# DLRM tower: pair products regrouped into nine blocks of three features, with their evacuation and layer 2 split between ScalarE and VectorE

A Trainium2 kernel in raw Bass, reviewed for correctness before it was run.

## The reference

~~~python
import numpy as np
import jax
import jax.numpy as jnp
def _softmax(x, axis=-1):
    return jax.nn.softmax(x, axis=axis)
def _gelu(x):
    return jax.nn.gelu(x, approximate=True)
def _silu(x):
    return jax.nn.silu(x)
def _sigmoid(x):
    return jax.nn.sigmoid(x)
def _layernorm(x, axis=-1, eps=1e-05):
    m = jnp.mean(x, axis=axis, keepdims=True)
    v = jnp.var(x, axis=axis, keepdims=True)
    return (x - m) / jnp.sqrt(v + eps)
def _scatter_add(tgt, idx, src, axis=0):
    return tgt.at[idx].add(src)
def _segment_sum(src, seg, n):
    return jax.ops.segment_sum(src, seg, n)
kernel_name = 'mk_dlrm_tower_d1_rec_r8_dd72c4'
def setup_inputs(seed: int=0):
    np.random.seed(seed)
    _w = jnp.asarray
    def _rec_inputs():
        import jax
        import jax.numpy as jnp
        _tk = jax.random.key(seed)
        ids = jnp.stack([jax.random.randint(jax.random.fold_in(_tk, 200 + f), (512,), 0, v, jnp.int32) for f, v in enumerate([125000, 1000, 1000, 1250, 1250, 1000, 1000, 12500, 12500, 1250, 1000, 1000, 1250, 1250, 1000, 12500, 1250, 1250, 12500, 1000, 12500, 1250, 12500, 1250, 12500, 1000])], axis=1)
        tbl_0 = 0.05 * jax.random.normal(jax.random.fold_in(_tk, 500 + 0), (125000, 128), jnp.float32)
        tbl_1 = 0.05 * jax.random.normal(jax.random.fold_in(_tk, 500 + 1), (1000, 128), jnp.float32)
        tbl_2 = 0.05 * jax.random.normal(jax.random.fold_in(_tk, 500 + 2), (1000, 128), jnp.float32)
        tbl_3 = 0.05 * jax.random.normal(jax.random.fold_in(_tk, 500 + 3), (1250, 128), jnp.float32)
        tbl_4 = 0.05 * jax.random.normal(jax.random.fold_in(_tk, 500 + 4), (1250, 128), jnp.float32)
        tbl_5 = 0.05 * jax.random.normal(jax.random.fold_in(_tk, 500 + 5), (1000, 128), jnp.float32)
        tbl_6 = 0.05 * jax.random.normal(jax.random.fold_in(_tk, 500 + 6), (1000, 128), jnp.float32)
        tbl_7 = 0.05 * jax.random.normal(jax.random.fold_in(_tk, 500 + 7), (12500, 128), jnp.float32)
        tbl_8 = 0.05 * jax.random.normal(jax.random.fold_in(_tk, 500 + 8), (12500, 128), jnp.float32)
        tbl_9 = 0.05 * jax.random.normal(jax.random.fold_in(_tk, 500 + 9), (1250, 128), jnp.float32)
        tbl_10 = 0.05 * jax.random.normal(jax.random.fold_in(_tk, 500 + 10), (1000, 128), jnp.float32)
        tbl_11 = 0.05 * jax.random.normal(jax.random.fold_in(_tk, 500 + 11), (1000, 128), jnp.float32)
        tbl_12 = 0.05 * jax.random.normal(jax.random.fold_in(_tk, 500 + 12), (1250, 128), jnp.float32)
        tbl_13 = 0.05 * jax.random.normal(jax.random.fold_in(_tk, 500 + 13), (1250, 128), jnp.float32)
        tbl_14 = 0.05 * jax.random.normal(jax.random.fold_in(_tk, 500 + 14), (1000, 128), jnp.float32)
        tbl_15 = 0.05 * jax.random.normal(jax.random.fold_in(_tk, 500 + 15), (12500, 128), jnp.float32)
        tbl_16 = 0.05 * jax.random.normal(jax.random.fold_in(_tk, 500 + 16), (1250, 128), jnp.float32)
        tbl_17 = 0.05 * jax.random.normal(jax.random.fold_in(_tk, 500 + 17), (1250, 128), jnp.float32)
        tbl_18 = 0.05 * jax.random.normal(jax.random.fold_in(_tk, 500 + 18), (12500, 128), jnp.float32)
        tbl_19 = 0.05 * jax.random.normal(jax.random.fold_in(_tk, 500 + 19), (1000, 128), jnp.float32)
        tbl_20 = 0.05 * jax.random.normal(jax.random.fold_in(_tk, 500 + 20), (12500, 128), jnp.float32)
        tbl_21 = 0.05 * jax.random.normal(jax.random.fold_in(_tk, 500 + 21), (1250, 128), jnp.float32)
        tbl_22 = 0.05 * jax.random.normal(jax.random.fold_in(_tk, 500 + 22), (12500, 128), jnp.float32)
        tbl_23 = 0.05 * jax.random.normal(jax.random.fold_in(_tk, 500 + 23), (1250, 128), jnp.float32)
        tbl_24 = 0.05 * jax.random.normal(jax.random.fold_in(_tk, 500 + 24), (12500, 128), jnp.float32)
        tbl_25 = 0.05 * jax.random.normal(jax.random.fold_in(_tk, 500 + 25), (1000, 128), jnp.float32)
        _rk = jax.random.fold_in(_tk, 7)
        r_dense_x = -0.000514642 + 1.00011 * jax.random.normal(jax.random.fold_in(_rk, 101), (512, 128), jnp.float32)
        W_top1 = 0.0456912 * jax.random.normal(jax.random.fold_in(_tk, 801), (479, 512), jnp.float32)
        W_top2 = 0.0441942 * jax.random.normal(jax.random.fold_in(_tk, 802), (512, 256), jnp.float32)
        W_top3 = 0.0625 * jax.random.normal(jax.random.fold_in(_tk, 803), (256, 1), jnp.float32)
        b_top1 = jnp.zeros((512,), jnp.float32)
        b_top2 = jnp.zeros((256,), jnp.float32)
        return (r_dense_x, ids, tbl_0, tbl_1, tbl_2, tbl_3, tbl_4, tbl_5, tbl_6, tbl_7, tbl_8, tbl_9, tbl_10, tbl_11, tbl_12, tbl_13, tbl_14, tbl_15, tbl_16, tbl_17, tbl_18, tbl_19, tbl_20, tbl_21, tbl_22, tbl_23, tbl_24, tbl_25, W_top1, b_top1, W_top2, b_top2, W_top3)
    r_dense_x, ids, tbl_0, tbl_1, tbl_2, tbl_3, tbl_4, tbl_5, tbl_6, tbl_7, tbl_8, tbl_9, tbl_10, tbl_11, tbl_12, tbl_13, tbl_14, tbl_15, tbl_16, tbl_17, tbl_18, tbl_19, tbl_20, tbl_21, tbl_22, tbl_23, tbl_24, tbl_25, W_top1, b_top1, W_top2, b_top2, W_top3 = _rec_inputs()
    def _L0_rec_setup():
        import jax, jax.numpy as jnp
        import numpy as np
        F = 26
        D = 128
        B = 2048
        _TRIU_I, _TRIU_J = np.triu_indices(F + 1, k=1)
        _TRIU_I = jnp.asarray(_TRIU_I)
        _TRIU_J = jnp.asarray(_TRIU_J)
        key = jax.random.key(seed)
        k1, k2 = jax.random.split(key)
        sparse_x = jax.random.normal(k1, (B, F, D), dtype=jnp.float32)
        dense_x = jax.random.normal(k2, (B, D), dtype=jnp.float32)
        return {'sparse_x': sparse_x, 'dense_x': dense_x}
    _L0_rec_all = _L0_rec_setup()
    _L0_rec_in = {k: v for k, v in _L0_rec_all.items() if k in ()}
    del _L0_rec_all
    return {'r_dense_x': r_dense_x, 'ids': ids, 'tbl_0': tbl_0, 'tbl_1': tbl_1, 'tbl_2': tbl_2, 'tbl_3': tbl_3, 'tbl_4': tbl_4, 'tbl_5': tbl_5, 'tbl_6': tbl_6, 'tbl_7': tbl_7, 'tbl_8': tbl_8, 'tbl_9': tbl_9, 'tbl_10': tbl_10, 'tbl_11': tbl_11, 'tbl_12': tbl_12, 'tbl_13': tbl_13, 'tbl_14': tbl_14, 'tbl_15': tbl_15, 'tbl_16': tbl_16, 'tbl_17': tbl_17, 'tbl_18': tbl_18, 'tbl_19': tbl_19, 'tbl_20': tbl_20, 'tbl_21': tbl_21, 'tbl_22': tbl_22, 'tbl_23': tbl_23, 'tbl_24': tbl_24, 'tbl_25': tbl_25, 'W_top1': W_top1, 'b_top1': b_top1, 'W_top2': W_top2, 'b_top2': b_top2, 'W_top3': W_top3}
def reference(r_dense_x, ids, tbl_0, tbl_1, tbl_2, tbl_3, tbl_4, tbl_5, tbl_6, tbl_7, tbl_8, tbl_9, tbl_10, tbl_11, tbl_12, tbl_13, tbl_14, tbl_15, tbl_16, tbl_17, tbl_18, tbl_19, tbl_20, tbl_21, tbl_22, tbl_23, tbl_24, tbl_25, W_top1, b_top1, W_top2, b_top2, W_top3):
    import jax
    import jax.numpy as jnp
    def _L0_rec_ref(sparse_x, dense_x):
        import jax, jax.numpy as jnp
        import numpy as np
        F = 26
        D = 128
        B = 2048
        _TRIU_I, _TRIU_J = np.triu_indices(F + 1, k=1)
        _TRIU_I = jnp.asarray(_TRIU_I)
        _TRIU_J = jnp.asarray(_TRIU_J)
        combined = jnp.concatenate([sparse_x, dense_x[:, None, :]], axis=1)
        interact = jnp.einsum('bfd,bgd->bfg', combined, combined)
        return interact[:, _TRIU_I, _TRIU_J]
    e = jnp.stack([tbl_0[ids[:, 0]], tbl_1[ids[:, 1]], tbl_2[ids[:, 2]], tbl_3[ids[:, 3]], tbl_4[ids[:, 4]], tbl_5[ids[:, 5]], tbl_6[ids[:, 6]], tbl_7[ids[:, 7]], tbl_8[ids[:, 8]], tbl_9[ids[:, 9]], tbl_10[ids[:, 10]], tbl_11[ids[:, 11]], tbl_12[ids[:, 12]], tbl_13[ids[:, 13]], tbl_14[ids[:, 14]], tbl_15[ids[:, 15]], tbl_16[ids[:, 16]], tbl_17[ids[:, 17]], tbl_18[ids[:, 18]], tbl_19[ids[:, 19]], tbl_20[ids[:, 20]], tbl_21[ids[:, 21]], tbl_22[ids[:, 22]], tbl_23[ids[:, 23]], tbl_24[ids[:, 24]], tbl_25[ids[:, 25]]], axis=1)
    z = _L0_rec_ref(e, r_dense_x)
    z = z.reshape(z.shape[0], -1)
    h = jnp.concatenate([z, r_dense_x], axis=1)
    h = jnp.maximum(h @ W_top1 + b_top1, 0.0)
    h = jnp.maximum(h @ W_top2 + b_top2, 0.0)
    y = h @ W_top3
    return y
_drawn_inputs = setup_inputs
def setup_inputs(seed=0):
    import zlib
    import numpy as np
    out = dict(_drawn_inputs(seed))
    spreads = {'b_top1': (0.0, 0.1), 'b_top2': (0.0, 0.1)}
    factors = {}
    for name, (base, spread) in spreads.items():
        noise = np.random.default_rng([zlib.crc32(name.encode()), seed]).standard_normal(out[name].shape)
        drawn = base * np.exp(spread * noise) if base else spread * noise
        out[name] = jnp.asarray(drawn.astype(out[name].dtype))
    for name, factor in factors.items():
        out[name] = (out[name] * factor).astype(out[name].dtype)
    return out
~~~

## The kernel before

This version passed the check below.

~~~python
from contextlib import ExitStack
import concourse.bass as bass
from concourse import mybir
F32 = mybir.dt.float32
F32R = mybir.dt.float32r
I32 = mybir.dt.int32
ACT = mybir.ActivationFunctionType
ALU = mybir.AluOpType
P = 128
D = 128
TABLES = 26
DENSE = TABLES
SLOTS = 32
GROUP = P // SLOTS
J = TABLES
JR = 4
JB = -(-J // JR)
FIRSTS = [min(JR * jb + JR, J) for jb in range(JB)]
SLOT0 = [sum(FIRSTS[:jb]) for jb in range(JB)]
NSLOT = sum(FIRSTS)
TURN = 4
BANK = 512
ROWS1 = 1000
LOADS = 3
CH = 8
RP = ROWS1 // CH
RP16 = RP // 15 * 15
SMALL = (1, 2, 5, 6, 10, 11, 14, 19, 25)
FEATURES = [f for f in range(TABLES) if f not in SMALL] + list(SMALL) + [DENSE]
HOT_FROM = (22, 19, 19, 19)
TILES = len(HOT_FROM)
HOT = list(range(TABLES - 1, min(HOT_FROM) - 1, -1))
HOT_TILE = [next(t for t in range(TILES) if HOT_FROM[t] <= f) for f in HOT]
def turns_of(t):
    return [range(f, min(f + TURN, HOT_FROM[t])) for f in range(0, HOT_FROM[t], TURN)]
DOTS, TURN1, TURN2, LAYER1 = range(4)
BEFORE = (
    ("hththththtt", "", "h", "ht"),
    ("tttt", "t", "t", "ttt"),
    ("", "t", "t", "ttt"),
    ("", "", "", ""),
)
HOTS_FIRST = 5
HOTS_AMID = 1
HOTS_AFTER = (1, 0, 0, 0)
def fills():
    turns = [(t, q) for t in range(TILES) for q in range(len(turns_of(t)))]
    number = hot = turn = 0
    out = []
    for places in BEFORE:
        out.append([])
        for place in places:
            out[-1].append([])
            for kind in place:
                out[-1][-1].append((number, hot, None) if kind == "h" else (number, None, turns[turn]))
                hot, turn, number = hot + (kind == "h"), turn + (kind == "t"), number + 1
    assert hot == len(HOT) and turn == len(turns)
    return out
FILLS = fills()
HOT_FILL = [n for tile in FILLS for place in tile for n, hot, _ in place if hot is not None]
COMPLETE = [1 + max(n for tile in FILLS for place in tile for n, hot, turn in place
                    if (hot is not None and HOT_TILE[hot] <= t) or (turn is not None and turn[0] <= t))
            for t in range(TILES)]
def dlrm_tower(nc, ids, hot_ids, row_numbers, tables, dense_t, w1_pairs, w1_dense, b1, w2, b2, w3, eye, out):
    batch = ids.shape[0]
    tiles = batch // P
    assert tiles == TILES
    groups = P // GROUP
    per_bank = BANK // (GROUP * J)
    dot_banks = groups // per_bank
    n1, n2 = w1_dense.shape[1], w2.shape[2]
    m1, m2 = n1 // P, n2 // P
    DOTB = 2
    gather_at = [sum(HOT_FROM[:t]) for t in range(TILES)]
    ctx = ExitStack()
    with ctx:
        def sb(name, shape, dt=F32):
            return ctx.enter_context(nc.sbuf_tensor(name, shape, dt))
        def sem(name):
            return ctx.enter_context(nc.semaphore(name))
        ids_sb = sb("ids_sb", [P, tiles, TABLES], I32)
        rows = sb("rows", [P, sum(HOT_FROM), D])
        table_sb = sb("table_sb", [RP, LOADS, CH * D])
        high = sb("high", [RP, 2, CH * D], F32R)
        low = sb("low", [RP, 2, CH * D], F32R)
        hot_ids_sb = sb("hot_ids_sb", [P, LOADS, batch], I32)
        one_hot = sb("one_hot", [RP, 2, CH, batch], F32R)
        numbers = sb("numbers", [RP, CH])
        columns = sb("columns", [P, tiles, P, SLOTS])
        dots = sb("dots", [P, 2, JB * JR, groups])
        pairs_by_sample = sb("pairs_by_sample", [P, GROUP, NSLOT])
        pairs = sb("pairs", [NSLOT, GROUP, JR, groups])
        h1 = sb("h1", [P, m1, P])
        h2 = sb("h2", [P, m2, P])
        y_sb = sb("y_sb", [1, batch])
        dense_sb = sb("dense_sb", [P, batch])
        eye_sb = sb("eye_sb", [P, P])
        w1p = sb("w1p", [NSLOT, JR, n1])
        w1d = sb("w1d", [P, n1])
        w2_sb = sb("w2_sb", [P, m1, n2])
        w3_sb = sb("w3_sb", [P, m2])
        b1_sb = sb("b1_sb", [P, m1])
        b2_sb = sb("b2_sb", [P, m2])
        fill_ps = ctx.enter_context(nc.psum_tensor("fill_ps", [P, 2, TURN, P], F32))
        dot_ps = ctx.enter_context(nc.psum_tensor("dot_ps", [P, DOTB, BANK], F32))
        mid_ps = ctx.enter_context(nc.psum_tensor("mid_ps", [P, 2, 4, P], F32))
        pairs_ps = ctx.enter_context(nc.psum_tensor("pairs_ps", [P, GROUP, P], F32))
        out_ps = ctx.enter_context(nc.psum_tensor("out_ps", [P, 4, P], F32))
        ids_in = sem("ids_in")
        eye_in = sem("eye_in")
        dense_in = sem("dense_in")
        w1_in = sem("w1_in")
        w2_in = sem("w2_in")
        small_in = sem("small_in")
        gathered = [[sem(f"gathered_{t}_{q}") for q in range(len(turns_of(t)))] for t in range(tiles)]
        table_in = [sem(f"table_in_{n}") for n in range(len(HOT))]
        numbers_in = sem("numbers_in")
        high_set = sem("high_set")
        low_set = sem("low_set")
        one_hot_set = sem("one_hot_set")
        zero_slots = sem("zero_slots")
        zero_dots = sem("zero_dots")
        dense_set = sem("dense_set")
        filled = sem("filled")
        columns_set = sem("columns_set")
        dotted = sem("dotted")
        dots_set_dve = sem("dots_set_dve")
        dots_set_act = sem("dots_set_act")
        dots_turned = sem("dots_turned")
        by_sample = sem("by_sample")
        pairs_turned = sem("pairs_turned")
        pairs_set = sem("pairs_set")
        h1_done = sem("h1_done")
        h1_set = sem("h1_set")
        h2_done = sem("h2_done")
        h2_set = sem("h2_set")
        y_done = sem("y_done")
        y_set = sem("y_set")
        y_out = sem("y_out")
        def diagonal(t, k, dot, s):
            lanes = slice(s * SLOTS, (s + 1) * SLOTS)
            products = dot_ps[lanes, dot % DOTB, 0:per_bank * GROUP * J].rearrange(
                "p (g s j) -> p g s j", s=GROUP, j=J)[:, :, s, :]
            kept = dots[lanes, t % 2, 0:J, k * per_bank:(k + 1) * per_bank].rearrange("p j g -> p g j")
            return kept, products
        block = ctx.enter_context(nc.Block())
        @block.sync
        def _(sp):
            sp.dma_start(ids_sb[:, :, :], ids.rearrange("(t p) f -> p t f", p=P)).then_inc(ids_in, 16)
            def load_table(n):
                if n >= LOADS:
                    sp.wait_ge(low_set, n - LOADS + 1)
                    sp.wait_ge(high_set, n - LOADS + 1)
                    sp.wait_ge(one_hot_set, CH * (n - LOADS + 1))
                sp.dma_start(hot_ids_sb[:, n % LOADS, :], hot_ids[n:n + 1, :].to_broadcast([P, batch])).then_inc(table_in[n], 16)
                table = tables[FEATURES[HOT[n]]].rearrange("(p k) d -> p (k d)", k=CH)
                sp.dma_start(table_sb[0:RP16, n % LOADS, :], table[0:RP16, :]).then_inc(table_in[n], 16)
                sp.dma_start(table_sb[RP16:RP, n % LOADS, :], table[RP16:RP, :]).then_inc(table_in[n], 16)
            sp.dma_start(numbers[:, :], row_numbers).then_inc(numbers_in, 16)
            load_table(0)
            sp.dma_start(eye_sb[:, :], eye).then_inc(eye_in, 16)
            load_table(1)
            sp.dma_start(dense_sb[:, :], dense_t).then_inc(dense_in, 16)
            sp.dma_start(b1_sb[:, :], b1).then_inc(small_in, 16)
            sp.dma_start(b2_sb[:, :], b2).then_inc(small_in, 16)
            sp.dma_start(w3_sb[:, :], w3).then_inc(small_in, 16)
            for n in range(2, len(HOT)):
                load_table(n)
                if 2 <= n < 2 + JR:
                    sp.dma_start(w1p[:, n - 2, :], w1_pairs[:, n - 2, :]).then_inc(w1_in, 16)
            sp.dma_start(w1d[:, :], w1_dense).then_inc(w1_in, 16)
            sp.dma_start(w2_sb[:, :, :], w2).then_inc(w2_in, 16)
            sp.wait_ge(y_set, tiles)
            sp.dma_start(out.rearrange("b a -> a b"), y_sb[:, :]).then_inc(y_out, 16)
            sp.wait_ge(y_out, 16)
        @block.gpsimd
        def _(pool):
            pool.wait_ge(ids_in, 16)
            for t in range(tiles):
                for slot in range(HOT_FROM[t]):
                    f = FEATURES[slot]
                    nc.gpsimd.indirect_dma_start(
                        out=rows[:, gather_at[t] + slot, :], out_offset=None, in_=tables[f],
                        in_offset=bass.IndirectOffsetOnAxis(ap=ids_sb[:, t, f:f + 1], axis=0),
                    ).then_inc(gathered[t][slot // TURN], 16)
        @block.tensor
        def _(pe):
            def fill(t, place):
                for number, hot, turn in FILLS[t][place]:
                    if number >= 2:
                        pe.wait_ge(columns_set, number - 1)
                    bank = fill_ps[:, number % 2, :, :]
                    if hot is None:
                        tile, q = turn
                        slots = turns_of(tile)[q]
                        pe.wait_ge(gathered[tile][q], 16 * len(slots))
                        for c, slot in enumerate(slots):
                            last = nc.tensor.transpose(bank[:, c, :], rows[:, gather_at[tile] + slot, :], eye_sb[:, :])
                    else:
                        first = HOT_TILE[hot]
                        for part, part_set in ((high, high_set), (low, low_set)):
                            pe.wait_ge(part_set, hot + 1)
                            for k in range(CH):
                                if part is high:
                                    pe.wait_ge(one_hot_set, CH * hot + k + 1)
                                last = nc.tensor.matmul(
                                    bank[:, first:, :].rearrange("d t b -> d (t b)"),
                                    part[:, hot % 2, k * D:(k + 1) * D], one_hot[:, hot % 2, k, first * P:],
                                    start=part is high and k == 0, stop=part is low and k == CH - 1)
                    last.then_inc(filled, 1)
            def layer2(t):
                if t == 0:
                    pe.wait_ge(w2_in, 16)
                else:
                    pe.wait_ge(y_set, t)
                for n in range(m2):
                    for m in range(m1):
                        if n == 0:
                            pe.wait_ge(h1_set, m1 * t + m + 1)
                        last = nc.tensor.matmul(out_ps[:, n, :], w2_sb[:, m, n * P:(n + 1) * P], h1[:, m, :],
                                                start=m == 0, stop=m == m1 - 1)
                last.then_inc(h2_done, 1)
            def layer3(t):
                if t == 0:
                    pe.wait_ge(small_in, 48)
                pe.wait_ge(h2_set, m2 * (t + 1))
                for n in range(m2):
                    last = nc.tensor.matmul(out_ps[0:1, m2, :], w3_sb[:, n:n + 1], h2[:, n, :],
                                            start=n == 0, stop=n == m2 - 1)
                last.then_inc(y_done, 1)
            dot = 0
            pe.wait_ge(eye_in, 16)
            for t in range(tiles):
                fill(t, DOTS)
                if t == 0:
                    pe.wait_ge(zero_slots, tiles)
                pe.wait_ge(dense_set, t + 1)
                pe.wait_ge(columns_set, COMPLETE[t])
                for k in range(dot_banks):
                    if dot >= DOTB:
                        pe.wait_ge(dots_set_dve, dot - DOTB + 1)
                        pe.wait_ge(dots_set_act, dot - DOTB + 1)
                    for c in range(per_bank):
                        g = k * per_bank + c
                        group = columns[:, t, g * GROUP:(g + 1) * GROUP, :]
                        last = nc.tensor.matmul(
                            dot_ps[:, dot % DOTB, c * GROUP * J:(c + 1) * GROUP * J],
                            group.rearrange("d s f -> d (s f)"), group[:, :, 1:1 + J],
                            start=True, stop=True)
                    last.then_inc(dotted, 1)
                    dot += 1
                if t:
                    layer2(t - 1)
                fill(t, TURN1)
                if t:
                    pe.wait_ge(h1_set, m1 * t)
                pe.wait_ge(dots_set_dve, dot)
                pe.wait_ge(dots_set_act, dot)
                if t == 0:
                    pe.wait_ge(zero_dots, 1)
                for jb in range(JB):
                    last = nc.tensor.transpose(
                        mid_ps[:, jb // 4, jb % 4, :],
                        dots[:, t % 2, jb * JR:(jb + 1) * JR, :].rearrange("p j g -> p (j g)"), eye_sb[:, :])
                    if jb in (3, JB - 1):
                        last.then_inc(dots_turned, 1)
                if t:
                    layer3(t - 1)
                fill(t, TURN2)
                pe.wait_ge(by_sample, 2 * (t + 1))
                for s in range(GROUP):
                    last = nc.tensor.transpose(pairs_ps[0:NSLOT, s, :], pairs_by_sample[:, s, :], eye_sb[:, :])
                last.then_inc(pairs_turned, 1)
                fill(t, LAYER1)
                if t == 0:
                    pe.wait_ge(w1_in, 16 * (JR + 1))
                dense = dense_sb[:, t * P:(t + 1) * P].rearrange("d (g s) -> d s g", s=GROUP)
                for m in range(m1):
                    hidden = mid_ps[:, m // 2, m % 2, :]
                    nc.tensor.matmul(hidden, w1d[:, m * P:(m + 1) * P], dense, start=True, stop=False)
                    if m == 0:
                        pe.wait_ge(pairs_set, t + 1)
                    for jr in range(JR):
                        last = nc.tensor.matmul(hidden, w1p[:, jr, m * P:(m + 1) * P], pairs[:, :, jr, :],
                                                start=False, stop=jr == JR - 1)
                    if m % 2:
                        last.then_inc(h1_done, 1)
            layer2(tiles - 1)
            layer3(tiles - 1)
        @block.scalar
        def _(act):
            def high_part(n):
                act.wait_ge(table_in[n], 48)
                if n >= 2:
                    act.wait_ge(filled, HOT_FILL[n - 2] + 1)
                nc.scalar.activation(high[:, n % 2, :], table_sb[:, n % LOADS, :], ACT.Copy).then_inc(high_set, 1)
            def fill(t, place):
                for number, hot, turn in FILLS[t][place]:
                    act.wait_ge(filled, number + 1)
                    bank = fill_ps[:, number % 2, :, :]
                    if hot is None:
                        tile, slots = turn[0], turns_of(turn[0])[turn[1]]
                        nc.scalar.activation(
                            columns[:, tile, :, slots.start:slots.stop].rearrange("d b f -> d f b"),
                            bank[:, 0:len(slots), :], ACT.Copy).then_inc(columns_set, 1)
                    else:
                        nc.scalar.activation(columns[:, HOT_TILE[hot]:, :, HOT[hot]], bank[:, HOT_TILE[hot]:, :],
                                             ACT.Copy).then_inc(columns_set, 1)
                        if hot + 2 < len(HOT):
                            high_part(hot + 2)
            high_part(0)
            act.wait_ge(eye_in, 16)
            for t in range(tiles):
                spare = columns[:, t, :, DENSE + 1:SLOTS]
                nc.scalar.activation(spare, eye_sb[:, :, None].to_broadcast(list(spare.shape)), ACT.Copy,
                                     scale=0.0).then_inc(zero_slots, 1)
            high_part(1)
            def second_hidden(t):
                act.wait_ge(h2_done, t + 1)
                if t:
                    act.wait_ge(y_done, t)
                for n in range(m2):
                    nc.scalar.activation(h2[:, n, :], out_ps[:, n, :], ACT.Relu,
                                         bias=b2_sb[:, n:n + 1]).then_inc(h2_set, 1)
            dot = 0
            for t in range(tiles):
                fill(t, DOTS)
                for k in range(dot_banks):
                    act.wait_ge(dotted, dot + 1)
                    if t >= 2 and k == 0:
                        act.wait_ge(dots_turned, 2 * (t - 1))
                    for s in range(GROUP // 2, GROUP):
                        kept, products = diagonal(t, k, dot, s)
                        last = nc.scalar.activation(kept, products, ACT.Copy)
                    last.then_inc(dots_set_act, 1)
                    dot += 1
                if t:
                    second_hidden(t - 1)
                fill(t, TURN1)
                fill(t, TURN2)
                act.wait_ge(pairs_turned, t + 1)
                nc.scalar.activation(pairs.rearrange("p s j g -> p s (j g)"), pairs_ps[0:NSLOT, :, :],
                                     ACT.Copy).then_inc(pairs_set, 1)
                fill(t, LAYER1)
                if t == 0:
                    act.wait_ge(small_in, 48)
                for m in range(m1):
                    if m % 2 == 0:
                        act.wait_ge(h1_done, 2 * t + m // 2 + 1)
                    nc.scalar.activation(h1[:, m, :], mid_ps[:, m // 2, m % 2, :], ACT.Relu,
                                         bias=b1_sb[:, m:m + 1]).then_inc(h1_set, 1)
            second_hidden(tiles - 1)
        @block.vector
        def _(dve):
            def one_hot_chunk(n, k):
                first = HOT_TILE[n] * P
                if k == 0:
                    dve.wait_ge(table_in[n], 48)
                    if n >= 2:
                        dve.wait_ge(filled, HOT_FILL[n - 2] + 1)
                made = nc.vector.tensor_scalar(one_hot[:, n % 2, k, first:], hot_ids_sb[0:RP, n % LOADS, first:],
                                               numbers[:, k:k + 1], None, ALU.is_equal)
                made.then_inc(one_hot_set, 1)
            def low_part(n):
                dve.wait_ge(high_set, n + 1)
                nc.vector.tensor_tensor(low[:, n % 2, :], table_sb[:, n % LOADS, :], high[:, n % 2, :].bitcast(F32),
                                        ALU.subtract).then_inc(low_set, 1)
            def hot_part(n):
                for k in range(CH):
                    one_hot_chunk(n, k)
                low_part(n)
            dve.wait_ge(numbers_in, 16)
            hot_part(0)
            nc.vector.memset(dots[:, :, J:JB * JR, :], 0.0).then_inc(zero_dots, 1)
            dve.wait_ge(dense_in, 16)
            for t in range(tiles):
                nc.vector.tensor_copy(columns[:, t, :, DENSE], dense_sb[:, t * P:(t + 1) * P]).then_inc(dense_set, 1)
            for n in range(1, HOTS_FIRST):
                hot_part(n)
            def outputs(t):
                dve.wait_ge(y_done, t + 1)
                nc.vector.tensor_copy(y_sb[:, t * P:(t + 1) * P].rearrange("p (g s) -> p s g", s=GROUP),
                                      out_ps[0:1, m2, :].rearrange("p (s g) -> p s g", s=GROUP)).then_inc(y_set, 1)
            assert dot_banks == CH
            hot = HOTS_FIRST
            dot = 0
            for t in range(tiles):
                for k in range(dot_banks):
                    dve.wait_ge(dotted, dot + 1)
                    if t >= 2 and k == 0:
                        dve.wait_ge(dots_turned, 2 * (t - 1))
                    for s in range(GROUP // 2):
                        kept, products = diagonal(t, k, dot, s)
                        last = nc.vector.tensor_copy(kept, products)
                    last.then_inc(dots_set_dve, 1)
                    if t == 0 and HOTS_AMID:
                        one_hot_chunk(hot, k)
                    dot += 1
                if t:
                    dve.wait_ge(pairs_turned, t)
                for jb in range(JB):
                    if jb in (0, 4):
                        dve.wait_ge(dots_turned, 2 * t + jb // 4 + 1)
                    last = nc.vector.tensor_copy(
                        pairs_by_sample[:, :, SLOT0[jb]:SLOT0[jb] + FIRSTS[jb]],
                        mid_ps[:, jb // 4, jb % 4, :].rearrange("p (s i) -> p s i", s=GROUP)[:, :, 0:FIRSTS[jb]])
                    if jb in (3, JB - 1):
                        last.then_inc(by_sample, 1)
                if t:
                    outputs(t - 1)
                if t == 0 and HOTS_AMID:
                    low_part(hot)
                    hot += 1
                for _ in range(HOTS_AFTER[t]):
                    hot_part(hot)
                    hot += 1
            outputs(tiles - 1)
def kernel(r_dense_x, ids, W_top1, b_top1, W_top2, b_top2, W_top3, **tables):
    import numpy as np
    import concourse.bacc as bacc
    from concourse.bass_utils import run_bass_kernel_spmd
    W_top1 = np.asarray(W_top1)
    row_of = np.zeros((TABLES + 1, TABLES + 1), np.int64)
    first, second = np.triu_indices(TABLES + 1, k=1)
    row_of[first, second] = row_of[second, first] = np.arange(len(first))
    w1_pairs = np.zeros((NSLOT, JR, W_top1.shape[1]), W_top1.dtype)
    for jb in range(JB):
        for jr in range(JR):
            j = jb * JR + jr
            for i in range(min(j + 1, FIRSTS[jb]) if j < J else 0):
                w1_pairs[SLOT0[jb] + i, jr] = W_top1[row_of[FEATURES[i], FEATURES[j + 1]]]
    def on_partitions(a):
        return np.asarray(a).reshape(-1, P, *np.asarray(a).shape[1:]).swapaxes(0, 1)
    arrays = {f"tbl_{f}": np.asarray(tables[f"tbl_{f}"]) for f in range(TABLES)}
    arrays |= {
        "ids": np.asarray(ids), "hot_ids": np.asarray(ids).T[[FEATURES[f] for f in HOT]],
        "row_numbers": np.arange(ROWS1, dtype=np.float32).reshape(RP, CH), "dense_t": np.asarray(r_dense_x).T, "w1_pairs": w1_pairs,
        "w1_dense": W_top1[len(first):], "b1": on_partitions(b_top1), "w2": on_partitions(W_top2),
        "b2": on_partitions(b_top2), "w3": on_partitions(W_top3)[:, :, 0], "eye": np.eye(P, dtype=np.float32),
    }
    arrays = {f"in_{k}": np.ascontiguousarray(a) for k, a in arrays.items()}
    nc = bacc.Bacc("TRN2", target_bir_lowering=False, num_devices=1)
    ap = {k[3:]: nc.dram_tensor(k, a.shape, mybir.dt.from_np(a.dtype), kind="ExternalInput").ap() for k, a in arrays.items()}
    out = nc.dram_tensor("out_y", (ids.shape[0], 1), F32, kind="ExternalOutput").ap()
    dlrm_tower(nc, ap["ids"], ap["hot_ids"], ap["row_numbers"], [ap[f"tbl_{f}"] for f in range(TABLES)], ap["dense_t"], ap["w1_pairs"],
               ap["w1_dense"], ap["b1"], ap["w2"], ap["b2"], ap["w3"], ap["eye"], out)
    return run_bass_kernel_spmd(nc, [arrays], core_ids=[0]).results[0]["out_y"]
~~~

## The change

The change takes 27 features as the moving side of the pair products and groups them in nine blocks of three. The padded memset disappears, and layer 1 needs three pair matmuls per output block instead of four. The turned blocks are spread over both `mid_ps` banks and the `pairs_ps` bank so that ScalarE and VectorE evacuate them side by side, and layer 2's two halves are divided between the same engines. Column fills now also run in the middle of the dot products. Layer 1's dense matmuls go ahead of the wait for the pairs, and the last tile starts with the previous tile's layers 2 and 3.

~~~diff
--- before.py
+++ after.py
@@ -11,14 +11,15 @@
 TABLES = 26
 DENSE = TABLES
 SLOTS = 32
 GROUP = P // SLOTS
-J = TABLES
-JR = 4
-JB = -(-J // JR)
-FIRSTS = [min(JR * jb + JR, J) for jb in range(JB)]
-SLOT0 = [sum(FIRSTS[:jb]) for jb in range(JB)]
-NSLOT = sum(FIRSTS)
+J = DENSE + 1
+JR = 3
+JB = J // JR
+FIRSTS = [JR * jb + JR - 1 for jb in range(JB)]
+ROW0 = [sum(FIRSTS[:jb]) for jb in range(JB)]
+NROW = sum(FIRSTS)
+TURNED = (range(JB - 1, JB - 5, -1), range(JB - 5, JB - 9, -1), range(JB - 9, -1, -1))
 TURN = 4
 BANK = 512
 ROWS1 = 1000
 LOADS = 3
@@ -32,14 +33,15 @@
 HOT = list(range(TABLES - 1, min(HOT_FROM) - 1, -1))
 HOT_TILE = [next(t for t in range(TILES) if HOT_FROM[t] <= f) for f in HOT]
 def turns_of(t):
     return [range(f, min(f + TURN, HOT_FROM[t])) for f in range(0, HOT_FROM[t], TURN)]
-DOTS, TURN1, TURN2, LAYER1 = range(4)
+DOTS, AMID1, AMID2, TURN1, TURN2, LAYER1 = range(6)
+AMID = {2: AMID1, 5: AMID2}
 BEFORE = (
-    ("hththththtt", "", "h", "ht"),
-    ("tttt", "t", "t", "ttt"),
-    ("", "t", "t", "ttt"),
-    ("", "", "", ""),
+    ("hthththttht", "t", "t", "", "h", "tth"),
+    ("t", "t", "t", "t", "t", "t"),
+    ("", "t", "t", "t", "t", ""),
+    ("t", "", "", "", "", ""),
 )
 HOTS_FIRST = 5
 HOTS_AMID = 1
 HOTS_AFTER = (1, 0, 0, 0)
@@ -69,8 +71,9 @@
     per_bank = BANK // (GROUP * J)
     dot_banks = groups // per_bank
     n1, n2 = w1_dense.shape[1], w2.shape[2]
     m1, m2 = n1 // P, n2 // P
+    assert m2 == 2 and [len(b) for b in TURNED] == [4, 4, 1]
     DOTB = 2
     gather_at = [sum(HOT_FROM[:t]) for t in range(TILES)]
     ctx = ExitStack()
     with ctx:
@@ -86,17 +89,17 @@
         hot_ids_sb = sb("hot_ids_sb", [P, LOADS, batch], I32)
         one_hot = sb("one_hot", [RP, 2, CH, batch], F32R)
         numbers = sb("numbers", [RP, CH])
         columns = sb("columns", [P, tiles, P, SLOTS])
-        dots = sb("dots", [P, 2, JB * JR, groups])
-        pairs_by_sample = sb("pairs_by_sample", [P, GROUP, NSLOT])
-        pairs = sb("pairs", [NSLOT, GROUP, JR, groups])
+        dots = sb("dots", [P, 2, J, groups])
+        pairs_by_sample = sb("pairs_by_sample", [JR * groups, GROUP, NROW])
+        pairs = sb("pairs", [NROW, GROUP, JR, groups])
         h1 = sb("h1", [P, m1, P])
         h2 = sb("h2", [P, m2, P])
         y_sb = sb("y_sb", [1, batch])
         dense_sb = sb("dense_sb", [P, batch])
         eye_sb = sb("eye_sb", [P, P])
-        w1p = sb("w1p", [NSLOT, JR, n1])
+        w1p = sb("w1p", [NROW, JR, n1])
         w1d = sb("w1d", [P, n1])
         w2_sb = sb("w2_sb", [P, m1, n2])
         w3_sb = sb("w3_sb", [P, m2])
         b1_sb = sb("b1_sb", [P, m1])
@@ -118,26 +121,36 @@
         high_set = sem("high_set")
         low_set = sem("low_set")
         one_hot_set = sem("one_hot_set")
         zero_slots = sem("zero_slots")
-        zero_dots = sem("zero_dots")
         dense_set = sem("dense_set")
         filled = sem("filled")
         columns_set = sem("columns_set")
         dotted = sem("dotted")
         dots_set_dve = sem("dots_set_dve")
         dots_set_act = sem("dots_set_act")
         dots_turned = sem("dots_turned")
-        by_sample = sem("by_sample")
+        by_sample_act = sem("by_sample_act")
+        by_sample_dve = sem("by_sample_dve")
         pairs_turned = sem("pairs_turned")
         pairs_set = sem("pairs_set")
         h1_done = sem("h1_done")
         h1_set = sem("h1_set")
         h2_done = sem("h2_done")
-        h2_set = sem("h2_set")
+        h2_set_act = sem("h2_set_act")
+        h2_set_dve = sem("h2_set_dve")
         y_done = sem("y_done")
         y_set = sem("y_set")
         y_out = sem("y_out")
+        def turned_dots(jb):
+            bank = next(n for n, blocks in enumerate(TURNED) if jb in blocks)
+            at = TURNED[bank].index(jb)
+            return pairs_ps[0:JR * groups, at, :] if bank == 2 else mid_ps[0:JR * groups, bank, at, :]
+        def hidden2(n):
+            return (out_ps[:, 0, :], pairs_ps[:, 0, :])[n]
+        def keep_pairs(copy, jb):
+            return copy(pairs_by_sample[:, :, ROW0[jb]:ROW0[jb] + FIRSTS[jb]],
+                        turned_dots(jb).rearrange("p (s i) -> p s i", s=GROUP)[:, :, 0:FIRSTS[jb]])
         def diagonal(t, k, dot, s):
             lanes = slice(s * SLOTS, (s + 1) * SLOTS)
             products = dot_ps[lanes, dot % DOTB, 0:per_bank * GROUP * J].rearrange(
                 "p (g s j) -> p g s j", s=GROUP, j=J)[:, :, s, :]
@@ -216,23 +229,28 @@
                 for n in range(m2):
                     for m in range(m1):
                         if n == 0:
                             pe.wait_ge(h1_set, m1 * t + m + 1)
-                        last = nc.tensor.matmul(out_ps[:, n, :], w2_sb[:, m, n * P:(n + 1) * P], h1[:, m, :],
+                        last = nc.tensor.matmul(hidden2(n), w2_sb[:, m, n * P:(n + 1) * P], h1[:, m, :],
                                                 start=m == 0, stop=m == m1 - 1)
-                last.then_inc(h2_done, 1)
+                    last.then_inc(h2_done, 1)
             def layer3(t):
                 if t == 0:
                     pe.wait_ge(small_in, 48)
-                pe.wait_ge(h2_set, m2 * (t + 1))
+                pe.wait_ge(h2_set_act, t + 1)
+                pe.wait_ge(h2_set_dve, t + 1)
                 for n in range(m2):
                     last = nc.tensor.matmul(out_ps[0:1, m2, :], w3_sb[:, n:n + 1], h2[:, n, :],
                                             start=n == 0, stop=n == m2 - 1)
                 last.then_inc(y_done, 1)
             dot = 0
             pe.wait_ge(eye_in, 16)
             for t in range(tiles):
+                if t == tiles - 1:
+                    layer2(t - 1)
                 fill(t, DOTS)
+                if t == tiles - 1:
+                    layer3(t - 1)
                 if t == 0:
                     pe.wait_ge(zero_slots, tiles)
                 pe.wait_ge(dense_set, t + 1)
                 pe.wait_ge(columns_set, COMPLETE[t])
@@ -244,46 +262,50 @@
                         g = k * per_bank + c
                         group = columns[:, t, g * GROUP:(g + 1) * GROUP, :]
                         last = nc.tensor.matmul(
                             dot_ps[:, dot % DOTB, c * GROUP * J:(c + 1) * GROUP * J],
-                            group.rearrange("d s f -> d (s f)"), group[:, :, 1:1 + J],
+                            group.rearrange("d s f -> d (s f)"), group[:, :, 0:J],
                             start=True, stop=True)
                     last.then_inc(dotted, 1)
                     dot += 1
-                if t:
+                    if k in AMID:
+                        fill(t, AMID[k])
+                if 0 < t < tiles - 1:
                     layer2(t - 1)
                 fill(t, TURN1)
                 if t:
                     pe.wait_ge(h1_set, m1 * t)
+                    pe.wait_ge(h2_set_dve, t)
                 pe.wait_ge(dots_set_dve, dot)
                 pe.wait_ge(dots_set_act, dot)
-                if t == 0:
-                    pe.wait_ge(zero_dots, 1)
-                for jb in range(JB):
-                    last = nc.tensor.transpose(
-                        mid_ps[:, jb // 4, jb % 4, :],
-                        dots[:, t % 2, jb * JR:(jb + 1) * JR, :].rearrange("p j g -> p (j g)"), eye_sb[:, :])
-                    if jb in (3, JB - 1):
-                        last.then_inc(dots_turned, 1)
-                if t:
+                for blocks in TURNED:
+                    for jb in blocks:
+                        last = nc.tensor.transpose(
+                            turned_dots(jb),
+                            dots[:, t % 2, jb * JR:(jb + 1) * JR, :].rearrange("p j g -> p (j g)"), eye_sb[:, :])
+                    last.then_inc(dots_turned, 1)
+                if 0 < t < tiles - 1:
                     layer3(t - 1)
                 fill(t, TURN2)
-                pe.wait_ge(by_sample, 2 * (t + 1))
+                pe.wait_ge(by_sample_act, t + 1)
+                pe.wait_ge(by_sample_dve, t + 1)
                 for s in range(GROUP):
-                    last = nc.tensor.transpose(pairs_ps[0:NSLOT, s, :], pairs_by_sample[:, s, :], eye_sb[:, :])
+                    last = nc.tensor.transpose(pairs_ps[0:NROW, s, 0:JR * groups], pairs_by_sample[:, s, :],
+                                               eye_sb[0:JR * groups, 0:JR * groups])
                 last.then_inc(pairs_turned, 1)
                 fill(t, LAYER1)
                 if t == 0:
                     pe.wait_ge(w1_in, 16 * (JR + 1))
                 dense = dense_sb[:, t * P:(t + 1) * P].rearrange("d (g s) -> d s g", s=GROUP)
                 for m in range(m1):
-                    hidden = mid_ps[:, m // 2, m % 2, :]
-                    nc.tensor.matmul(hidden, w1d[:, m * P:(m + 1) * P], dense, start=True, stop=False)
-                    if m == 0:
-                        pe.wait_ge(pairs_set, t + 1)
+                    nc.tensor.matmul(mid_ps[:, m // 2, m % 2, :], w1d[:, m * P:(m + 1) * P], dense,
+                                     start=m % 2 == 0, stop=False, skip_group_check=True)
+                pe.wait_ge(pairs_set, t + 1)
+                for m in range(m1):
                     for jr in range(JR):
-                        last = nc.tensor.matmul(hidden, w1p[:, jr, m * P:(m + 1) * P], pairs[:, :, jr, :],
-                                                start=False, stop=jr == JR - 1)
+                        last = nc.tensor.matmul(mid_ps[:, m // 2, m % 2, :], w1p[:, jr, m * P:(m + 1) * P],
+                                                pairs[:, :, jr, :], start=False, stop=jr == JR - 1,
+                                                skip_group_check=True)
                     if m % 2:
                         last.then_inc(h1_done, 1)
             layer2(tiles - 1)
             layer3(tiles - 1)
@@ -315,32 +337,38 @@
                 nc.scalar.activation(spare, eye_sb[:, :, None].to_broadcast(list(spare.shape)), ACT.Copy,
                                      scale=0.0).then_inc(zero_slots, 1)
             high_part(1)
             def second_hidden(t):
-                act.wait_ge(h2_done, t + 1)
+                act.wait_ge(h2_done, m2 * t + 1)
                 if t:
                     act.wait_ge(y_done, t)
-                for n in range(m2):
-                    nc.scalar.activation(h2[:, n, :], out_ps[:, n, :], ACT.Relu,
-                                         bias=b2_sb[:, n:n + 1]).then_inc(h2_set, 1)
+                nc.scalar.activation(h2[:, 0, :], hidden2(0), ACT.Relu, bias=b2_sb[:, 0:1]).then_inc(h2_set_act, 1)
             dot = 0
             for t in range(tiles):
+                if t == tiles - 1:
+                    second_hidden(t - 1)
                 fill(t, DOTS)
                 for k in range(dot_banks):
                     act.wait_ge(dotted, dot + 1)
                     if t >= 2 and k == 0:
-                        act.wait_ge(dots_turned, 2 * (t - 1))
+                        act.wait_ge(dots_turned, len(TURNED) * (t - 1))
                     for s in range(GROUP // 2, GROUP):
                         kept, products = diagonal(t, k, dot, s)
                         last = nc.scalar.activation(kept, products, ACT.Copy)
                     last.then_inc(dots_set_act, 1)
                     dot += 1
-                if t:
+                    if k in AMID:
+                        fill(t, AMID[k])
+                if 0 < t < tiles - 1:
                     second_hidden(t - 1)
                 fill(t, TURN1)
+                act.wait_ge(dots_turned, len(TURNED) * t + 1)
+                for jb in TURNED[0]:
+                    last = keep_pairs(lambda kept, pairs: nc.scalar.activation(kept, pairs, ACT.Copy), jb)
+                last.then_inc(by_sample_act, 1)
                 fill(t, TURN2)
                 act.wait_ge(pairs_turned, t + 1)
-                nc.scalar.activation(pairs.rearrange("p s j g -> p s (j g)"), pairs_ps[0:NSLOT, :, :],
+                nc.scalar.activation(pairs.rearrange("p s j g -> p s (j g)"), pairs_ps[0:NROW, :, 0:JR * groups],
                                      ACT.Copy).then_inc(pairs_set, 1)
                 fill(t, LAYER1)
                 if t == 0:
                     act.wait_ge(small_in, 48)
@@ -370,51 +398,58 @@
                     one_hot_chunk(n, k)
                 low_part(n)
             dve.wait_ge(numbers_in, 16)
             hot_part(0)
-            nc.vector.memset(dots[:, :, J:JB * JR, :], 0.0).then_inc(zero_dots, 1)
             dve.wait_ge(dense_in, 16)
             for t in range(tiles):
                 nc.vector.tensor_copy(columns[:, t, :, DENSE], dense_sb[:, t * P:(t + 1) * P]).then_inc(dense_set, 1)
             for n in range(1, HOTS_FIRST):
                 hot_part(n)
+            def second_hidden(t):
+                dve.wait_ge(h2_done, m2 * (t + 1))
+                nc.vector.tensor_scalar(h2[:, 1, :], hidden2(1), b2_sb[:, 1:2], 0.0, ALU.add, ALU.max)\
+                    .then_inc(h2_set_dve, 1)
             def outputs(t):
                 dve.wait_ge(y_done, t + 1)
                 nc.vector.tensor_copy(y_sb[:, t * P:(t + 1) * P].rearrange("p (g s) -> p s g", s=GROUP),
                                       out_ps[0:1, m2, :].rearrange("p (s g) -> p s g", s=GROUP)).then_inc(y_set, 1)
             assert dot_banks == CH
+            dve.wait_ge(small_in, 48)
             hot = HOTS_FIRST
             dot = 0
             for t in range(tiles):
+                if t == tiles - 1:
+                    second_hidden(t - 1)
+                    outputs(t - 1)
                 for k in range(dot_banks):
                     dve.wait_ge(dotted, dot + 1)
                     if t >= 2 and k == 0:
-                        dve.wait_ge(dots_turned, 2 * (t - 1))
+                        dve.wait_ge(dots_turned, len(TURNED) * (t - 1))
                     for s in range(GROUP // 2):
                         kept, products = diagonal(t, k, dot, s)
                         last = nc.vector.tensor_copy(kept, products)
                     last.then_inc(dots_set_dve, 1)
                     if t == 0 and HOTS_AMID:
                         one_hot_chunk(hot, k)
                     dot += 1
+                if 0 < t < tiles - 1:
+                    second_hidden(t - 1)
                 if t:
                     dve.wait_ge(pairs_turned, t)
-                for jb in range(JB):
-                    if jb in (0, 4):
-                        dve.wait_ge(dots_turned, 2 * t + jb // 4 + 1)
-                    last = nc.vector.tensor_copy(
-                        pairs_by_sample[:, :, SLOT0[jb]:SLOT0[jb] + FIRSTS[jb]],
-                        mid_ps[:, jb // 4, jb % 4, :].rearrange("p (s i) -> p s i", s=GROUP)[:, :, 0:FIRSTS[jb]])
-                    if jb in (3, JB - 1):
-                        last.then_inc(by_sample, 1)
-                if t:
+                for bank in (1, 2):
+                    dve.wait_ge(dots_turned, len(TURNED) * t + bank + 1)
+                    for jb in TURNED[bank]:
+                        last = keep_pairs(nc.vector.tensor_copy, jb)
+                last.then_inc(by_sample_dve, 1)
+                if 0 < t < tiles - 1:
                     outputs(t - 1)
                 if t == 0 and HOTS_AMID:
                     low_part(hot)
                     hot += 1
                 for _ in range(HOTS_AFTER[t]):
                     hot_part(hot)
                     hot += 1
+            second_hidden(tiles - 1)
             outputs(tiles - 1)
 def kernel(r_dense_x, ids, W_top1, b_top1, W_top2, b_top2, W_top3, **tables):
     import numpy as np
     import concourse.bacc as bacc
@@ -422,14 +457,14 @@
     W_top1 = np.asarray(W_top1)
     row_of = np.zeros((TABLES + 1, TABLES + 1), np.int64)
     first, second = np.triu_indices(TABLES + 1, k=1)
     row_of[first, second] = row_of[second, first] = np.arange(len(first))
-    w1_pairs = np.zeros((NSLOT, JR, W_top1.shape[1]), W_top1.dtype)
+    w1_pairs = np.zeros((NROW, JR, W_top1.shape[1]), W_top1.dtype)
     for jb in range(JB):
         for jr in range(JR):
             j = jb * JR + jr
-            for i in range(min(j + 1, FIRSTS[jb]) if j < J else 0):
-                w1_pairs[SLOT0[jb] + i, jr] = W_top1[row_of[FEATURES[i], FEATURES[j + 1]]]
+            for i in range(j):
+                w1_pairs[ROW0[jb] + i, jr] = W_top1[row_of[FEATURES[i], FEATURES[j]]]
     def on_partitions(a):
         return np.asarray(a).reshape(-1, P, *np.asarray(a).shape[1:]).swapaxes(0, 1)
     arrays = {f"tbl_{f}": np.asarray(tables[f"tbl_{f}"]) for f in range(TABLES)}
     arrays |= {
~~~

## The check

The check is the build for the chip, then a run in the instruction-level simulator with its race detector on. The run must end, and the outputs must be finite and agree with the reference within bounds. The ways it can end:

A. it passes
B. a data race: two accesses to the same memory (SBUF, PSUM or DRAM) that nothing orders, a PSUM bank conflict among them
C. a semaphore race: a wait that different increments can meet, or an increment or clear that is not ordered with a wait and can change what the wait sees
D. deadlock or hang: instructions wait on each other for ever, whether the build finds the cycle, the simulator stops, or the run times out
E. NaN or inf turns up in an output or on the way
F. wrong values: finite, but they differ from the reference by more than the check allows
G. a read of memory that was never written or still holds another tile's data, or an access out of bounds
H. the build refuses the kernel: no space, an operand or instruction that the hardware rules do not allow, or a check of the builder such as low-precision accumulation
I. the chip stops the program with an error

## The review, before the run

**Shapes.** `J` = 27 and `JR` = 3 give `JB` = 9. `FIRSTS` = 2, 5, …, 26 sums to `NROW` = 126. `per_bank` = 512 // 108 = 4, so `dot_banks` = 8, and 432 columns fit one bank. A turned block is [96, 128]. The second transpose takes [96, 126] with `eye_sb[0:96, 0:96]` into [126, 96]. `dots` has exactly 27 rows, all copied, so dropping the memset leaves nothing unwritten. For j = 3jb + jr, i < j never exceeds `FIRSTS[jb]` - 1, and products with i >= j meet zero weights and are finite. SBUF use falls.

**Fill schedule.** `BEFORE` holds 7 h and 21 t, matching `HOT` and 6+5+5+5 turns. `COMPLETE` is 11, 18, 23, 28, and each tile has issued those fills before its wait. Fill n waits for `columns_set` >= n-1. ScalarE drains at the same places, including k = 2 and 5 through `AMID`. Hot 5 (fill 13) needs `low_part(5)`, which VectorE runs after its pair copies; their `dots_turned` comes before that fill. Hot 6 (fill 16) likewise waits on nothing later on PE.

**`pairs_ps` (three uses).**
- Turned block 0 is read by VectorE, and PE waits `by_sample_dve` before the pair transposes.
- Those are read by ScalarE, and PE waits `pairs_set` before the pair matmuls, hence before the next `layer2`.
- `hidden2(1)` is read by VectorE, and the new `pe.wait_ge(h2_set_dve, t)` guards the next turn.

**`out_ps`.** `hidden2(0)` is read by ScalarE after `h2_done` >= 2t+1, while PE writes the other bank. `layer3` waits `h2_set_act`. The next `layer2` waits `y_set`.

**`mid_ps`.** ScalarE reads bank 0 after `dots_turned` >= 3t+1 while PE fills bank 1. VectorE waits 3t+2 and 3t+3. Layer 1 follows both `by_sample` waits. The next turn waits `h1_set` >= 4t.

**Interleaved accumulation.** This deserves the least trust. Four dense matmuls open, and only m = 0 and 2 have `start=m % 2 == 0`. The Trainium skill's PSUM page says a starting matmul clears the written bits of its whole bank over the quadrants it covers. With 128 output rows, m = 1 and m = 3 therefore find clear bits and overwrite the old transposes. No further start hits the bank before its `w1p` matmuls add, so both sums hold. `skip_group_check=True` covers the grouping rule. `h1_done` comes after the odd m, when both halves of the bank are finished.

**SBUF reuse.**
- `h2[:, 0]`: ScalarE waits `y_done` >= t.
- `h2[:, 1]`: VectorE has already passed `outputs(t-1)`, in every tile and in the moved order of the last one.
- `h1`: the `h1_done` wait follows the earlier `layer2` in PE order.
- `pairs_by_sample`: ScalarE passed `pairs_turned` >= t in the previous tile, and VectorE waits for it explicitly.
- `dots[:, t % 2]`: `len(TURNED) * (t - 1)` is exactly tile t-2's last increment.
- `b2_sb` on VectorE: `dve.wait_ge(small_in, 48)`, which is all three loads.

**Counts.** `w1_in` gets 3+1 loads = 64 = 16*(`JR`+1). `h2_done` gets two per tile; VectorE waits 2(t+1). `y_set` reaches 4. The split `by_sample_*` and `h2_set_*` semaphores each have one incrementing engine.

**Last tile.** PE runs `layer2(2)`, fill 27, `layer3(2)`, then the dots. ScalarE runs `second_hidden(2)`, then drain 27. VectorE runs `second_hidden(2)`, then `outputs(2)`. `layer2(2)` needs `y_set` >= 2, which tile 2 set. There is no cycle.

**Numerics.** The pair products and the layers stay fp32. Add then max with 0 equals the biased Relu. Features 0–26 include the dense slot, and `row_of` is symmetric.

Chances: A 90, B 3, C 1, D 1, E 0.5, F 2, G 0.5, H 2, I 0.

Forecast: A

## The result

The version passed the check.

## Why

The run decides the main point: the build accepted the kernel, the simulation ended without a reported race, and the output agreed with the reference. The reasons below are read from the code. None of the slips named was run.

**Interleaved layer 1 sums.** Before, each block `m` ran its dense and pair matmuls to the end before the next block started. Now four dense matmuls run before any pair matmul, and two blocks share one `mid_ps` bank, as before. The line that keeps the sums right is `start=m % 2 == 0, stop=False, skip_group_check=True`. The Trainium skill's page "PSUM — Partial Sum Buffer" states that a starting matmul clears the written bits of its whole bank over the quadrants it writes. Blocks 0 and 2 write 128 partitions, so they clear all four quadrants. Blocks 1 and 3 then find clear bits and overwrite. No later start touches either bank before the pair matmuls add. With the old `start=True` on every block, block 1 would clear block 0's bits. Block 0's first pair matmul would then replace the dense part: wrong values.

**Three uses of `pairs_ps`.** Turned block 0 and `hidden2(1)` go to VectorE, and the turned pairs go to ScalarE. In tiles 1 and 2 the new `pe.wait_ge(h2_set_dve, t)` alone keeps PE's next turn off the bank while VectorE reads `hidden2(1)`. The `dots_set_dve` wait does not cover it, since VectorE copies its dots before it calls `second_hidden`. `by_sample_dve` and `pairs_set` order the other two uses.

**Separate banks per reader.** `dots_turned` rises once per bank of `TURNED`, three per tile. ScalarE reads bank 0 at 3t+1 while PE writes elsewhere. VectorE waits for 3t+2 and 3t+3. The reuse wait on `dots` was rescaled to `len(TURNED) * (t - 1)`, which is exactly the total after tile t-2.

**`h2_done` counts.** The increment moved inside the `n` loop, giving two per tile. ScalarE waits for 2t+1 and VectorE for 2t+2. Had it stayed outside, the kernel would hang. In tile 1 PE runs `layer2(0)`, makes one increment, and stands at `pe.wait_ge(h2_set_dve, t)`. VectorE stands in `second_hidden(0)` waiting for two. The second increment would come only from `layer2(1)`, beyond PE's wait.

**Last tile.** PE runs `layer2(2)`, a fill and `layer3(2)` before its dots. ScalarE and VectorE call `second_hidden(t - 1)` at the front of that tile as well. Had VectorE kept the place it has in tiles 1 and 2, PE would stand in `layer3(2)` before the dots, waiting for `h2_set_dve`. VectorE would stand at its first dot of the tile, waiting for `dotted` >= 25, which PE raises only after `layer3(2)`.

**Fills amid the dots.** PE and ScalarE both call `fill(t, AMID[k])` after k = 2 and 5, so fills and drains keep one order. `COMPLETE` is derived from `BEFORE` and comes to 11, 18, 23 and 28. Each tile issues and drains those fills before its dots need them.

**Layout.** 27 rows of `dots` are all written, so the dropped memset leaves no gap. Each block keeps 3jb+2 first features, enough for every i < j. The surplus products meet zero rows of `w1_pairs`.

The run does not settle which single waits are indispensable, how much numerical margin there is, or whether the kernel became faster.

## On a chip

Nothing shown ran on a chip, so timing and the gain from the split stay open. The interleaved sums rest on the written-bit rule, which the skill's PSUM page reports as measured on trn2. The same page says a collision on a bank and quadrant raises an error on the chip, so the semaphore order read from the code has to hold there too.

## The review in hindsight

The forecast was right. The deciding step was the passage on interleaved accumulation. It singled out the changed `start` flags and followed the bits through both blocks of a bank up to the pair matmuls: "No further start hits the bank before its `w1p` matmuls add, so both sums hold."

The walk through the three uses of `pairs_ps` was as useful, because it found the new wait that guards `hidden2(1)` against the next turn. Tracing the last tile separately on all three engines answered the deadlock question for that tile.

At least two reuses were left unstated. One is `dot_ps`, still guarded by `dots_set_dve` and `dots_set_act` at `dot - DOTB + 1`. The other is `pairs` in SBUF, which ScalarE rewrites only after a `pairs_turned` that follows the previous tile's layer 1 in PE order. Both hold, so the gaps did not affect the outcome.

## What to carry to other kernels

When accumulation groups that share a PSUM bank are interleaved, recheck every start flag: on trn2 a start clears the written bits of the whole bank over its quadrants, so among groups open together in one bank and quadrant only the first matmul issued there may carry it. Check also that this start covers every quadrant the later groups write and that the groups use disjoint columns. When one evacuation is divided between two engines, give each its own completion semaphore and recount each scaled wait. When a step moves earlier in one tile, move it on every engine that takes part, and lay the engines' orders side by side for that tile.
